# A change to a kernel

A Trainium2 kernel in raw Bass for eight cores. Each change is traced through the code before it is run; then its result is given, and at the end why.

## The inputs

From the reference program:

~~~python
kernel_name = 'mk_conv_seq_d2_conv_nchw256_258f44'
~~~

The reference program's inputs, by name, type and shape, before any split over the cores:

~~~text
x: float32 [4, 256, 64, 64]
L0_conv_theta_w: float32 [128, 256]
L0_conv_theta_b: float32 [128]
L0_conv_phi_w: float32 [128, 256]
L0_conv_phi_b: float32 [128]
L0_conv_g_w: float32 [128, 256]
L0_conv_g_b: float32 [128]
L0_conv_w_w: float32 [256, 128]
L0_conv_w_b: float32 [256]
L0_conv_gamma: float32 [256]
L0_conv_beta: float32 [256]
L1_conv_theta_w: float32 [32, 256]
L1_conv_theta_b: float32 [32]
L1_conv_phi_w: float32 [32, 256]
L1_conv_phi_b: float32 [32]
L1_conv_g_w: float32 [128, 256]
L1_conv_g_b: float32 [128]
L1_conv_out_w: float32 [256, 128]
L1_conv_out_b: float32 [256]
L1_conv_gamma: float32 [1]
~~~

## The kernel

This version passes the check below. Parts that the changes do not touch are left out, as marked.

~~~python
from contextlib import ExitStack
import concourse.bass as bass
from concourse import mybir
F32 = mybir.dt.float32
F32R = mybir.dt.float32r
ALU = mybir.AluOpType
ACT = mybir.ActivationFunctionType
AX = mybir.AxisListType
CORES = 8
P = 128
B, C, HW = 4, 256, 4096
W_IMG = 64
KT = C // P
CH = 512
NC = HW // CH
NP = B * NC
# ... lines 17 to 19 left out
NT = NC * B // CORES
D = C // 8
DV = C // 2
W1 = 2 * D + DV
# ... lines 24 to 31 left out
BN_EPS = 1e-5
EXP_LN_SET = 6
# ... lines 34 to 46 stand in the diff
WEIGHT_X_STEP = PROJECTIONS[PROJECTIONS.index(("tp", NC - 1)) + 1]
BANKS_P = 4
# ... lines 49 to 51 left out
    return next((m for m in range(1, NT) if shift_step(m) == s), None)
W_GH, W_GL = 0, KT * DV
W_TA = W_GL + KT * DV
W_SET = W_TA + KT * P
# ... lines 56 to 67 stand in the diff
        def sem(name):
            return ctx.enter_context(nc.semaphore(name))
        with nc.sbuf_tensor("xl", [P, NC, 2, KT, CH], F32) as xl_t:
# ... lines 71 to 73 left out
            pass
        xs_t = sb("xs", [P, NC, 2, KT, CH], F32R)
# ... lines 76 to 111 stand in the diff
              nc.sbuf_tensor("xT", [P, XTR, TL, XW], F32R) as xT_t):
            pass
        theta4 = sb("theta4", [P, NT, CH], F32R)
# ... lines 115 to 120 left out
        y_t = sb("y", [P, NT, 2, CH], F32R)
# ... lines 122 to 125 left out
        psum = ctx.enter_context(nc.psum_tensor("psum", [P, 8, 512], F32))
# ... lines 127 to 131 left out
            return psum[:, B_STEP] if m == 0 else psum[:, B_STEP + 1]
        xin = [sem(f"xin{i}") for i in range(XRING)]
# ... lines 134 to 148 stand in the diff
        w1_hi, w1_lo = sem("w1_hi"), sem("w1_lo")
        wy_mm, wy_hi, wy_lo = sem("wy_mm"), sem("wy_hi"), sem("wy_lo")
        vt_high, vt_parts = sem("vt_high"), sem("vt_parts")
        vx_mm, vx_hi, vx_lo = sem("vx_mm"), sem("vx_hi"), sem("vx_lo")
        xadd_in = [sem(f"xadd_in{i}") for i in range(2)]
        w_mm, w_sum, w_hi, w_lo = sem("w_mm"), sem("w_sum"), sem("w_hi"), sem("w_lo")
# ... lines 155 to 161 stand in the diff
        one_rows = sem("one_rows")
        g_mm, g_raw, g_bias = sem("g_mm"), sem("g_raw"), sem("g_bias")
        gt_mm, gt_hi, gt_lo = sem("gt_mm"), sem("gt_hi"), sem("gt_lo")
        e1_mm, mx, ex1, ln_done = sem("e1_mm"), sem("mx"), sem("ex1"), sem("ln_done")
        sh_all, sh_hi, sh_two = sem("sh_all"), sem("sh_hi"), sem("sh_two")
        sh_mm, sh_row = sem("sh_mm"), sem("sh_row")
        e2_mm, ex2, pt_hi, pt_lo = sem("e2_mm"), sem("ex2"), sem("pt_hi"), sem("pt_lo")
        pv_mm, o_hi, o_lo = sem("pv_mm"), sem("o_hi"), sem("o_lo")
        y_mm, y_ev, stored = sem("y_mm"), sem("y_ev"), [sem(f"stored{m}") for m in range(KT)]
# ... lines 171 to 183 left out
        def xs(p):
            return xs_t[:, p]
        def xl(p):
            return xl_t[:, p, 1]
        def smc(off, n=1, parts=P):
            return sm[0:parts, off:off + n]
# ... lines 190 to 193 left out
        def tp_bank(p):
            return bank("tp", p)
# ... lines 196 to 201 left out
        def y_bank(t, m):
            return m if t == NT - 1 else B_Y
        def pooled(ap):
# ... lines 205 to 217 stand in the diff
            for n in range(NP):
                b, c = divmod(n, NC)
# ... lines 220 to 226 left out
                if 0 <= n - EARLY_CONSTS_FROM < len(early_consts):
                    sp.dma_start(*early_consts[n - EARLY_CONSTS_FROM]).then_inc(consts, 16)
                if 0 <= n - LATE_CONSTS_FROM < len(late_consts):
                    sp.dma_start(*late_consts[n - LATE_CONSTS_FROM]).then_inc(consts_late, 16)
# ... lines 231 to 233 left out
            for m in range(NT):
                sp.wait_ge(th_hi, m + 1)
                sp.dma_start(theta4[2 * D:3 * D, m].bitcast(F32), theta4[0:D, m].bitcast(F32)).then_inc(th4[m], 16)
# ... lines 237 to 246 left out
            for m in range(KT):
                sp.wait_ge(stored[m], 16 * NT)
        @block.gpsimd
# ... lines 250 to 269 stand in the diff
                part = slice(p * PCH, (p + 1) * PCH)
                pool.wait_ge(phi_hi, p + 1)
                nc.gpsimd.tensor_scalar(phi4[0:D, part], phib[D:2 * D, p % 2], 1.0, 1.0, ALU.mult, ALU.mult).then_inc(phi_two, 1)
                pool.wait_ge(phi_two, p + 1)
                nc.gpsimd.tensor_tensor(phi4[2 * D:3 * D, part], phib[D:2 * D, p % 2], phi4[D:2 * D, part], ALU.subtract).then_inc(phi_lo, 1)
# ... lines 275 to 277 left out
            def probs_hi(s):
# ... lines 279 to 281 left out
                nc.gpsimd.tensor_scalar(pT[:, s % PRING, 0], expT[:, s % PRING], 1.0, 1.0, ALU.mult, ALU.mult).then_inc(pt_hi, 1)
# ... lines 283 to 285 left out
        def _(act):
            def gram_out(b):
                act.wait_ge(gram_mm, NC * (b + 1))
                if b >= 2:
                    act.wait_ge(mid_ev, DVE_RESULTS * (b - 2) + 1)
                for m in range(KT):
# ... lines 292 to 308 stand in the diff
            for n in range(NP):
                if n == 0:
                    for h in range(2):
                        act.wait_ge(xin_first[h], 16)
                        nc.scalar.copy(xT_hi(0)[:, half(h)], xt_in[:, 0, half(h)]).then_inc(tr_hi, 1)
                    continue
                act.wait_ge(xin[n % XRING], chunk_in(n))
                if n >= XTR:
                    act.wait_ge(gram_mm, n - XTR + 1)
# ... lines 318 to 360 stand in the diff
            def weight_g_hi():
                act.wait_ge(w_sum, 2)
# ... lines 363 to 369 stand in the diff
                if p == 0:
                    act.wait_ge(bias_ev, 1)
                nc.scalar.activation(theta4[0:D, p], psum[0:D, tp_bank(p)], ACT.Identity, bias=smc(S_BT, 1, D)).then_inc(th_hi, 1)
# ... lines 373 to 454 left out
        def _(pe):
            def split_product(o, wh, wl, vh, vl, start, stop):
                nc.tensor.matmul(o, wh, vh, start=start, stop=False)
                nc.tensor.matmul(o, wl, vh, start=False, stop=False)
                return nc.tensor.matmul(o, wh, vl, start=False, stop=stop)
            def gram(n):
# ... lines 461 to 463 left out
                else:
                    pe.wait_ge(ones_set, 1)
                if c == 0 and b >= 2:
                    pe.wait_ge(gram_ev, b - 1)
                for t in range(TL):
# ... lines 469 to 473 left out
                    nc.tensor.matmul(gram_bank(b, GRAM_C)[:, 0:SYMW], own[:, 0:P], own[:, 0:SYMW], start=first, stop=last)
                    nc.tensor.matmul(gram_bank(b, GRAM_A)[:, 0:SYMW], low[:, 0:P], own[:, 0:SYMW], start=first, stop=False)
# ... lines 476 to 600 stand in the diff
                for m in range(KT):
                    for k in range(KT):
                        ins = nc.tensor.matmul(psum[:, at, m * W1 + cols.start:m * W1 + cols.stop], a_s[:, k, m * P:(m + 1) * P],
                                               sw1_s[:, k, cols], start=(k == 0), stop=(k == KT - 1))
                ins.then_inc(w_mm, 1)
# ... lines 606 to 622 stand in the diff
                    pe.wait_ge(wy_lo, 1)
# ... lines 624 to 630 stand in the diff
                for k in range(KT):
                    w = wk(W_TA, P)[:, k]
                    ins = split_product(psum[0:2 * D, tp_bank(p)], w[:, 0:2 * D], w[:, 2 * D:4 * D], x_p[:, 0, k], x_p[:, 1, k],
                                        k == 0, k == KT - 1)
                ins.then_inc(th_mm, 1)
# ... lines 636 to 643 stand in the diff
                                        k == 0, k == KT - 1)
                ins.then_inc(g_mm, 1)
            def turn_g(p):
                pe.wait_ge(g_bias, p + 1)
                nc.tensor.transpose(psum[:, g_bank(p), 0:P], gpool[:, p % GPRING], ident[:]).then_inc(gt_mm, 1)
# ... lines 649 to 773 left out
        def _(dve):
            tt, ts, stt, cp = nc.vector.tensor_tensor, nc.vector.tensor_scalar, nc.vector.scalar_tensor_tensor, nc.vector.tensor_copy
            steps = [0]
            def then(ins):
                steps[0] += 1
                ins.then_inc(chain, 1)
                dve.wait_ge(chain, steps[0])
            def gram_sum(b):
                dve.wait_ge(gram_hl, b + 1)
                s, low = s1[:, b % 2], hl[:, b % 2]
# ... lines 784 to 827 stand in the diff
            for n in range(NP):
                b, c = divmod(n, NC)
                if n == 0:
                    for h in range(2):
                        dve.wait_ge(tr_hi, h + 1)
                        tt(xT_lo(0)[:, half(h)], xt_in[:, 0, half(h)], xT_hi(0)[:, half(h)], ALU.subtract).then_inc(tr_lo, 1)
                    continue
                dve.wait_ge(tr_hi, n + 2)
                tt(xT_lo(n), xt_in[:, n % XRING], xT_hi(n), ALU.subtract).then_inc(tr_lo, 1)
# ... lines 837 to 884 stand in the diff
            then(stt(h, r, -0.5, r, ALU.mult, ALU.mult))
            then(tt(h, h, v, ALU.mult))
            then(stt(r, h, 1.5, smc(S_RG, KT), ALU.add, ALU.mult))
            for cols in (slice(DV, W1), slice(0, DV)):
# ... lines 889 to 906 stand in the diff
                tt(w32[:, :, cols], o[:, :, cols], w1T_s[:, :, cols], ALU.add).then_inc(w_sum, 1)
            def weight_tp_lo():
                dve.wait_ge(w_hi, 1)
                tt(wk(W_TA, P)[:, :, 2 * D:4 * D], w32[:, :, DV:W1], wk(W_TA, P)[:, :, 0:2 * D], ALU.subtract).then_inc(w_lo, 1)
            def weight_g_lo():
# ... lines 912 to 918 stand in the diff
            def weight_x_lo():
                dve.wait_ge(wx_hi, 1)
                tt(wxl[:], psum[:, 2, 0:C], wxh[:], ALU.subtract).then_inc(wx_lo, 1)
            def y_out(t, m):
# ... lines 923 to 926 left out
                stt(ostage[:, m], psum[:, y_bank(t, m)], smc(S_FB + m), xadd[:, t % 2, m], ALU.add, ALU.add).then_inc(y_ev, 1)
            def theta_lo(p):
                dve.wait_ge(th_hi, p + 1)
                stt(theta4[D:2 * D, p], psum[0:D, tp_bank(p)], smc(S_BT, 1, D), theta4[0:D, p], ALU.add, ALU.subtract).then_inc(th_lo, 1)
# ... lines 931 to 1008 left out
def kernel(**inputs):
# ... lines 1010 to 1012 left out
    def a(name):
        return np.asarray(inputs[name])
    def tiles(w):
        return np.ascontiguousarray(w.reshape(KT, P, -1).transpose(1, 0, 2))
# ... lines 1017 to 1020 left out
    btp = np.zeros((P, 1), f)
# ... lines 1022 to 1029 stand in the diff
        "w1T": tiles(np.concatenate([a("L1_conv_g_w"), a("L1_conv_theta_w"), a("L1_conv_phi_w")]).T),
        "woT": np.ascontiguousarray(a("L1_conv_out_w").T),
# ... lines 1032 to 1056 left out
~~~

## The check

Each version is built for the chip and then run in the instruction-level simulator with its race detector on. The run must end, and the outputs must be finite and agree with the reference within bounds. A version can fail by a data race, a semaphore race, a deadlock, NaN or inf, wrong values, a read of memory that it has not written, or a refusal by the build. The simulator fills memory that was never written with NaN and refuses most reads of bytes that still belong to an earlier tile. The race detector takes semaphore waits and drains, with what follows from them, as order. Queue order serves between TensorE's matmuls and transposes, except in the row-tile case below; on another engine it does not order a compute instruction's write after an earlier compute instruction's read, whatever the distance. It also counts as data races, when nothing orders them, two engines on one PSUM bank and 32-partition quadrant, reads included; two matmuls from different row tiles of one tiling mode into one bank and quadrant; and two Pool instructions in which different Q7 cores both read or both write the same 16 partitions, the cores being counted from each operand's start partition. A wait on an engine's compute instruction covers its earlier compute instructions. Most reads of SBUF or PSUM bytes last written under another tensor's name are refused, padding included.

## Change 1, to the kernel above

~~~diff
--- before.py
+++ after.py
@@ -34,13 +34,12 @@
 XRING = 8
 XTR = 6
 X_LOADS = {20: 0, 22: 1, 24: 2, 26: 3, 27: 4, 28: 5, 30: 6, 31: 7}
-X_SPLITS = {19: 0, 23: 1, 27: 2, 30: 3}
+X_SPLITS = {19: (0,), 21: (1,), 23: (2,), 27: (3,), 29: (4,), 30: (5,), 31: (6, 7)}
 EARLY_CONSTS_FROM, LATE_CONSTS_FROM = 2, 16
-Q_CHUNK = 8
-FIRST_STAGE, STAGE_STEP = 1, 2
-OWN_A_CHUNK = 2 * NC + FIRST_STAGE + 3 * STAGE_STEP
+FIRST_STAGE, STAGE_STEP = 1, 1
 LEAD = 2
-DVE_X_SPLITS = 4
+OWN_Y_EARLY = {30: 0, 31: 1}
+LATE_SPLITS = 24
 GPRING = 4
 PROJECTED = "ttttttttgggggggg"
 PROJECTIONS = [("tp" if kind == "t" else "g", PROJECTED[:i].count(kind)) for i, kind in enumerate(PROJECTED)]
@@ -56,12 +55,17 @@
 XW = 2 * C + 2
 SYMW = C + 2
 GRAM_A, GRAM_B, GRAM_C = 0, 1, 2
-S_M, S_VAR, S_RT, S_S, S_H, S_CW, S_D, S_FB, S_GB, S_BT, S_BG, S_ONE, S_YV, S_RG, S_V, S_EPS, S_W = \
-    0, 8, 10, 12, 14, 16, 20, 22, 24, 26, 27, 28, 29, 31, 33, 35, 36
+S_VAR, S_RT, S_S, S_H, S_CW, S_D, S_FB, S_GB, S_BT, S_BG, S_RG, S_V, S_EPS, S_W = \
+    0, 2, 4, 6, 8, 12, 14, 16, 18, 19, 20, 22, 24, 26
 V_WB, V_GAM, V_BETA, V_BO, V_BTP, V_BG, V_G, V_BP, V_W = 0, 2, 4, 6, 8, 9, 10, 11, 12
-SYM, TEE, VEE, GRAM_VEE, COV, STAGES = 0, 1, 2, 3, 4, 5
+SYM, TEE, KAY, ZEE, COV, STAGES = 0, 1, 2, 3, 4, 5
 DVE_RESULTS = STAGES - 1
-def nonlocal_then_attention(nc, xT_in, x, wp, wgT, wtb, wwT, ww, w1T, woT, bgB, cols, eye, out):
+SIGNS = (1.0, 1.0, 1.0, -1.0, 1.0, -1.0 / B)
+NX = len(SIGNS)
+U_W = 2 * B + 1
+COV_W = U_W + DV
+ALL_W = COV_W + U_W + 2
+def nonlocal_then_attention(nc, xT_in, x, wpT, wgtT, wtb, wwT, ww, w1T, woT, bgB, cols, eye, out):
     with ExitStack() as ctx:
         def sb(name, shape, dt=F32):
             return ctx.enter_context(nc.sbuf_tensor(name, shape, dt))
@@ -76,36 +80,28 @@
         wset = sb("wset", [P, W_SET], F32R)
         woh, wol = sb("woh", [P, C], F32R), sb("wol", [P, C], F32R)
         ident = sb("ident", [P, P])
-        zero_bp, zero_m = sb("zero_bp", [P, P]), sb("zero_m", [P, KT, P])
-        zero_q, zero_r = sb("zero_q", [P, KT, P]), sb("zero_r", [P, P])
         sm = sb("sm", [P, S_W])
         vc = sb("vc", [P, V_W])
-        one = sb("one", [P, 1])
-        wp_s, wgT_s = sb("wp", [P, C]), sb("wgT", [P, KT, DV])
+        wpT_s, wgtT_s = sb("wpT", [P, KT, DV]), sb("wgtT", [P, KT, C])
         wtb_s, wwT_s = sb("wtb", [P, C + 1]), sb("wwT", [P, C])
-        ww_s, w1T_s = sb("ww", [P, KT, DV]), sb("w1T", [P, KT, W1])
+        ww_s, w1T_s = sb("ww", [P, KT, DV + U_W]), sb("w1T", [P, KT, W1])
         wo_s, bgB_s = sb("wo", [P, C]), sb("bgB", [P, DV])
-        q_s, r_s = sb("q", [P, KT, C]), sb("r", [P, C + 1])
+        r_s = sb("r", [P, KT, DV + NX])
         s1 = sb("s1", [P, 2, KT, SYMW])
         hl = sb("hl", [P, 2, KT, SYMW])
         e_s, t1_s = sb("e", [P, KT, C]), sb("t1", [P, KT, DV])
-        vt_s, evt_s = sb("vt", [P, KT, DV]), sb("evt", [P, KT, DV])
-        gb_s = sb("gb", [P, DV])
-        vc_row, vc_own = sb("vc_row", [P, DV]), sb("vc_own", [P, DV])
-        vm_row, vm_neg = sb("vm_row", [P, DV]), sb("vm_neg", [P, DV])
-        y_own, dev_row = sb("y_own", [P, DV]), sb("dev_row", [P, DV])
-        dev_sum, dev_mean = sb("dev_sum", [P, DV]), sb("dev_mean", [P, DV])
-        y_mean = sb("y_mean", [P, DV])
-        cov = sb("cov", [P, DV])
+        k_s = sb("k", [P, DV])
+        st_s, z_s = sb("st", [P, DV + NX]), sb("z", [P, DV + NX + 1])
+        signs, theta_bias = sb("signs", [P, NX]), sb("theta_bias", [P, NX])
+        offs, minus_own = sb("offs", [P, 2, 3]), sb("minus_own", [P, 2])
+        covu = sb("covu", [P, 2, COV_W])
         v_s, a_s = sb("v", [P, C]), sb("a", [P, KT, C])
         vt_hi, vt_lo = sb("vt_hi", [P, KT, DV], F32R), sb("vt_lo", [P, KT, DV], F32R)
         sww_s = sb("sww", [P, KT, DV])
         w1_parts = sb("w1_parts", [P, KT, 4 * D], F32R)
         wy_parts = sb("wy_parts", [P, 4 * D], F32R)
-        pre_row, pre_sum = sb("pre_row", [P, DV]), sb("pre_sum", [P, DV])
-        pre_mean, pre_y = sb("pre_mean", [P, DV]), sb("pre_y", [P, DV])
         wxh, wxl = sb("wxh", [P, C], F32R), sb("wxl", [P, C], F32R)
-        junk = sb("junk", [P, KT, DV])
+        junk = sb("junk", [P, KT, DV + U_W])
         sw1_s, w32 = sb("sw1", [P, KT, W1]), sb("w32", [P, KT, W1])
         gwo = sb("gwo", [P, C])
         with (nc.sbuf_tensor("in_ring", [P, XRING, TL, C], F32) as xt_in,
@@ -134,15 +130,15 @@
         xin_first = [sem(f"xin_first{h}") for h in range(2)]
         consts, consts_late = sem("consts"), sem("consts_late")
         tr_hi, tr_lo = sem("tr_hi"), sem("tr_lo")
-        ones_set, bp_set = sem("ones_set"), sem("bp_set")
-        q_mm, q_ev = sem("q_mm"), sem("q_ev")
+        ones_set, signs_set, biases_set = sem("ones_set"), sem("signs_set"), sem("biases_set")
         gram_mm, gram_hl, gram_ev = sem("gram_mm"), sem("gram_hl"), sem("gram_ev")
         mid_mm = sem("mid_mm")
         mid_ev = sem("mid_ev")
-        vee_out, gram_vee_out = sem("vee_out"), sem("gram_vee_out")
+        theta_mm, theta_out = sem("theta_mm"), sem("theta_out")
+        s_theta_mm, s_theta_out, z_out, z_cols = sem("s_theta_mm"), sem("s_theta_out"), sem("z_out"), sem("z_cols")
         own_mm, own_ev = sem("own_mm"), sem("own_ev")
         chain = sem("chain")
-        var_mm, col_ev, cw_mm = sem("var_mm"), sem("col_ev"), sem("cw_mm")
+        var_mm = sem("var_mm")
         variance, root = sem("variance"), sem("root")
         d_ready, bias_mm, bias_ev = sem("d_ready"), sem("bias_mm"), sem("bias_ev")
         sw_ready, sww_ready = sem("sw_ready"), sem("sww_ready")
@@ -155,7 +151,7 @@
         wx_mm, wx_hi, wx_lo = sem("wx_mm"), sem("wx_hi"), sem("wx_lo")
         wo_done = sem("wo_done")
         xst = [sem(f"xst{i}") for i in range(NC)]
-        xs_hi, xs_lo, xs_lo_pool = sem("xs_hi"), sem("xs_lo"), sem("xs_lo_pool")
+        xs_hi, xs_lo = sem("xs_hi"), sem("xs_lo")
         th_mm, th_hi, th_lo = sem("th_mm"), sem("th_hi"), sem("th_lo")
         th4 = [sem(f"th4_{i}") for i in range(NT)]
         phi_pool, phi_hi, phi_two, phi_lo = sem("phi_pool"), sem("phi_hi"), sem("phi_two"), sem("phi_lo")
@@ -205,13 +201,15 @@
             return ap.rearrange("p (r i c j) -> p r c i j", i=2, j=2, c=W_IMG // 2)
         def pool_grid(ap):
             return ap.rearrange("p (r c) -> p r c", c=W_IMG // 2)
-        early_consts = ((vc[:], cols), (wp_s[:], wp), (wtb_s[:], wtb), (ident[:], eye), (wgT_s[:], wgT), (bgB_s[:], bgB))
-        late_consts = ((wwT_s[:], wwT), (ww_s[:], ww), (w1T_s[:], w1T), (wo_s[:], woT))
+        early_consts = ((vc[:], cols), (wpT_s[:], wpT), (wtb_s[:], wtb), (ident[:], eye), (wgtT_s[:], wgtT), (bgB_s[:], bgB))
+        late_consts = ((wwT_s[:], wwT), (ww_s[:, :, 0:DV], ww), (w1T_s[:], w1T), (wo_s[:], woT))
         def stages_at(n):
             return [(b, stage) for b in range(B) for stage in range(STAGES) if NC * (b + 1) + FIRST_STAGE + STAGE_STEP * stage == n]
-        FILLS = {(B - 2, GRAM_VEE): 0, (B - 1, SYM): 1, (B - 1, TEE): 2, (B - 1, VEE): 3}
-        def stages_from(n):
-            return [at for later in range(n, NP + STAGE_STEP * STAGES + FIRST_STAGE) for at in stages_at(later)]
+        def own_bank(t):
+            return psum[:, (4, 2, 3, 5)[t]]
+        covu_flat = covu[:].rearrange("p s c -> p (s c)")
+        def u_at(b):
+            return covu[:, :, 2 * b:2 * b + 3]
         block = ctx.enter_context(nc.Block())
         @block.sync
         def _(sp):
@@ -250,20 +248,20 @@
         def _(pool):
             nc.gpsimd.memset(xT_t[:, :, :, C:C + 2].bitcast(F32), 1.0).then_inc(ones_set, 1)
             nc.gpsimd.memset(smc(S_EPS), BN_EPS)
-            nc.gpsimd.memset(one[:], 1.0)
-            nc.gpsimd.memset(zero_m[:], 0.0)
-            nc.gpsimd.memset(zero_q[:], 0.0)
-            nc.gpsimd.memset(zero_r[:], 0.0)
-            nc.gpsimd.memset(zero_bp[:], 0.0).then_inc(ones_set, 1)
-            pool.wait_ge(ones_set, 2)
+            for i, sign in enumerate(SIGNS):
+                nc.gpsimd.memset(signs[:, i:i + 1], sign)
+                ins = nc.gpsimd.memset(theta_bias[:, i:i + 1], sign if i % 3 else 0.0)
+            nc.gpsimd.memset(offs[:], 0.0).then_inc(signs_set, 1)
+            pool.wait_ge(signs_set, 1)
             pool.wait_ge(consts, 16 * len(early_consts))
-            nc.gpsimd.tensor_copy(zero_bp[:, 0:1], vc[:, V_BP:V_BP + 1]).then_inc(bp_set, 1)
-            for p in range(DVE_X_SPLITS, NC):
-                pool.wait_ge(xs_hi, p + 1)
-                nc.gpsimd.tensor_tensor(xs(p)[:, 1], xl(p), xs(p)[:, 0], ALU.subtract).then_inc(xs_lo_pool, 1)
+            nc.gpsimd.tensor_copy(z_s[:, DV + NX:DV + NX + 1], wtb_s[:, C:C + 1])
+            nc.gpsimd.tensor_scalar(theta_bias[:], theta_bias[:], wtb_s[:, C:C + 1], None, ALU.mult).then_inc(biases_set, 1)
+            pool.wait_ge(biases_set, 1)
+            for b in range(B):
+                pool.wait_ge(s_theta_out, b + 1)
+                nc.gpsimd.tensor_tensor(z_s[:, DV:DV + NX], st_s[:, DV:DV + NX], theta_bias[:], ALU.add).then_inc(z_cols, 1)
             pool.wait_ge(gram_mm, NP)
             pool.wait_ge(tr_lo, NP + 1)
-            pool.wait_ge(xs_lo_pool, NC - DVE_X_SPLITS)
             nc.gpsimd.memset(phi4[3 * D:3 * D + 2].bitcast(F32), 1.0).then_inc(one_rows, 1)
             pool.wait_ge(one_rows, 1)
             def keys_out(p):
@@ -292,17 +290,27 @@
                     ins = nc.scalar.activation(hl[:, b % 2, m], gram_bank(b, (GRAM_A, GRAM_B)[m])[:, 0:SYMW], ACT.Copy, scale=1.0 / HW)
                 ins.then_inc(gram_hl, 1)
             def image_out(b, stage):
-                act.wait_ge(mid_mm, STAGES * b + stage + 1)
-                if stage == VEE:
-                    if b == 0:
-                        nc.scalar.copy(vt_hi[:], psum[:, 0, 0:C].rearrange("p (k n) -> p k n", k=KT)).then_inc(vt_high, 1)
-                    if b == 1:
-                        act.wait_ge(vt_parts, 1)
-                    nc.scalar.copy(vt_s[:], psum[:, 0, 0:C].rearrange("p (k n) -> p k n", k=KT))
-                    nc.scalar.copy(vc_own[:] if b == 0 else vc_row[:], psum[:, 0, C:C + P]).then_inc(vee_out, 1)
-                else:
-                    nc.scalar.copy(evt_s[:], psum[:, 1, 0:C].rearrange("p (k n) -> p k n", k=KT))
-                    nc.scalar.copy(vm_row[:], psum[:, 1, C:C + P]).then_inc(gram_vee_out, 1)
+                if stage == TEE:
+                    act.wait_ge(theta_mm, b + 1)
+                    nc.scalar.copy(r_s[:, :, 0:DV], psum[:, 0, 0:C].rearrange("p (k n) -> p k n", k=KT)).then_inc(theta_out, 1)
+                elif stage == KAY:
+                    act.wait_ge(s_theta_mm, b + 1)
+                    if b >= 1:
+                        act.wait_ge(z_cols, b)
+                    nc.scalar.copy(st_s[:], psum[:, 0, C:C + P + NX]).then_inc(s_theta_out, 1)
+                elif stage == ZEE:
+                    act.wait_ge(mid_mm, STAGES * b + ZEE + 1)
+                    nc.scalar.copy(z_s[:, 0:DV], psum[:, 1, 0:DV]).then_inc(z_out, 1)
+            def own_v_out():
+                act.wait_ge(own_mm, 1)
+                nc.scalar.copy(vt_hi[:], psum[:, 1, 0:C].rearrange("p (k n) -> p k n", k=KT)).then_inc(vt_high, 1)
+                nc.scalar.copy(v_s[:], psum[:, 1, C:2 * C]).then_inc(own_ev, 1)
+            def own_a_out():
+                act.wait_ge(own_mm, 2)
+                nc.scalar.copy(a_s[:], psum[:, 1].rearrange("p (k n) -> p k n", k=KT)).then_inc(own_ev, 1)
+            def own_y_hi(t):
+                act.wait_ge(vx_mm, t + 1)
+                nc.scalar.copy(y_t[:, t, 0], own_bank(t)).then_inc(vx_hi, 1)
             def split_hi(p):
                 act.wait_ge(xst[p], 16)
                 nc.scalar.copy(xs(p)[:, 0], xl(p)).then_inc(xs_hi, 1)
@@ -318,43 +326,31 @@
                 nc.scalar.copy(xT_hi(n), xt_in[:, n % XRING]).then_inc(tr_hi, 1)
                 if n % NC == FIRST_STAGE and n > NC:
                     gram_out(n // NC - 1)
-                if n == Q_CHUNK + LEAD:
-                    act.wait_ge(q_mm, 1)
-                    nc.scalar.copy(q_s[:], psum[:, 0].rearrange("p (k n) -> p k n", k=KT))
-                    act.wait_ge(ones_set, 2)
-                    nc.scalar.copy(zero_q[:, :, 0], psum[:, 1, 0:KT])
-                    nc.scalar.copy(zero_r[:, 0:1], psum[:, 1, KT + C:KT + C + 1])
-                    nc.scalar.copy(r_s[:], psum[:, 1, KT:KT + C + 1]).then_inc(q_ev, 1)
                 for b, stage in stages_at(n - LEAD):
-                    if stage in (VEE, GRAM_VEE):
-                        image_out(b, stage)
-                    if (b, stage) == (0, GRAM_VEE):
-                        act.wait_ge(own_mm, 1)
-                        nc.scalar.copy(v_s[:], psum[:, 0, 0:C]).then_inc(own_ev, 1)
-                if n == OWN_A_CHUNK + LEAD:
-                    act.wait_ge(own_mm, 2)
-                    nc.scalar.copy(a_s[:], psum[:, 0].rearrange("p (k n) -> p k n", k=KT)).then_inc(own_ev, 1)
-                if n in X_SPLITS:
-                    split_hi(X_SPLITS[n])
+                    image_out(b, stage)
+                    if (b, stage) == (0, COV):
+                        own_v_out()
+                    if (b, stage) == (1, COV):
+                        own_a_out()
+                if n == LATE_SPLITS:
+                    act.wait_ge(consts_late, 16 * len(late_consts))
+                    nc.scalar.copy(w1_parts[:, :, 0:2 * D], w1T_s[:, :, DV:W1]).then_inc(w1_hi, 1)
+                for p in X_SPLITS.get(n, ()):
+                    split_hi(p)
+            own_y_hi(0)
             gram_out(B - 1)
-            for b, stage in stages_from(NP - LEAD):
-                if stage in (VEE, GRAM_VEE):
-                    image_out(b, stage)
-                if (b, stage) in FILLS:
-                    t = FILLS[b, stage]
-                    if t == 0:
-                        act.wait_ge(consts_late, 16 * len(late_consts))
-                        nc.scalar.copy(w1_parts[:, :, 0:2 * D], w1T_s[:, :, DV:W1]).then_inc(w1_hi, 1)
-                    act.wait_ge(vx_mm, t + 1)
-                    nc.scalar.copy(y_t[:, t, 0], psum[:, tp_bank(t)]).then_inc(vx_hi, 1)
-                    if t < NT - 1:
-                        split_hi(DVE_X_SPLITS + t)
-            split_hi(NC - 1)
+            own_y_hi(1)
+            image_out(B - 1, SYM)
+            own_y_hi(2)
+            image_out(B - 1, TEE)
+            own_y_hi(3)
+            image_out(B - 1, KAY)
+            image_out(B - 1, ZEE)
             act.wait_ge(variance, 1)
             nc.scalar.activation(smc(S_RT, KT), smc(S_VAR, KT), ACT.Sqrt, bias=smc(S_EPS), scale=1.0 / B).then_inc(root, 1)
             nc.scalar.add_instruction(mybir.InstLoadActFuncSet(name=nc.get_next_instruction_name(), act_func_set_id=EXP_LN_SET))
             act.wait_ge(wy_mm, 1)
-            nc.scalar.copy(wy_parts[:, 0:2 * D], psum[:, 0, 0:2 * D]).then_inc(wy_hi, 1)
+            nc.scalar.copy(wy_parts[:, 0:2 * D], psum[:, 1, 448:448 + 2 * D]).then_inc(wy_hi, 1)
             def weight_tp_hi():
                 act.wait_ge(w_sum, 1)
                 nc.scalar.copy(wk(W_TA, P)[:, :, 0:2 * D], w32[:, :, DV:W1]).then_inc(w_hi, 1)
@@ -363,7 +359,7 @@
                 nc.scalar.copy(wk(W_GH, DV), w32[:, :, 0:DV]).then_inc(w_hi, 1)
             def scaled_w():
                 for m in range(KT):
-                    ins = nc.scalar.activation(sww_s[:, m], ww_s[:, m], ACT.Copy, scale=smc(S_S + m))
+                    ins = nc.scalar.activation(sww_s[:, m], ww_s[:, m, 0:DV], ACT.Copy, scale=smc(S_S + m))
                 ins.then_inc(sww_ready, 1)
             def theta_hi(p):
                 act.wait_ge(th_mm, p + 1)
@@ -476,125 +472,102 @@
                     nc.tensor.matmul(gram_bank(b, GRAM_B)[:, 0:SYMW], low[:, P:2 * P], own[:, 0:SYMW], start=first, stop=last)
                     ins = nc.tensor.matmul(gram_bank(b, GRAM_A)[:, SYMW:SYMW + P + 2], own[:, P:2 * P], own[:, P:SYMW], start=False, stop=last)
                 ins.then_inc(gram_mm, 1)
-            def theta_phi_product():
-                pe.wait_ge(consts, 16 * len(early_consts))
-                pe.wait_ge(bp_set, 1)
-                for m in range(KT):
-                    nc.tensor.matmul(psum[:, 0, m * C:(m + 1) * C], wp_s[:, m * P:(m + 1) * P], wtb_s[:, 0:C], start=True, stop=True)
-                    nc.tensor.matmul(psum[:, 1, m:m + 1], wp_s[:, m * P:(m + 1) * P], wtb_s[:, C:C + 1], start=True, stop=True)
-                nc.tensor.matmul(psum[:, 1, KT:KT + C + 1], zero_bp[:], wtb_s[:], start=True, stop=True).then_inc(q_mm, 1)
             def image_product(b, stage):
                 if stage == SYM:
-                    if b == 0:
-                        pe.wait_ge(q_ev, 1)
-                    else:
-                        pe.wait_ge(vee_out, b)
-                        pe.wait_ge(mid_ev, DVE_RESULTS * b - 1)
-                        if b <= 2:
-                            pe.wait_ge(own_ev, b)
-                elif stage == GRAM_VEE:
-                    pe.wait_ge(vee_out, b + 1)
-                else:
-                    pe.wait_ge(mid_ev, DVE_RESULTS * b + (TEE if stage == TEE else VEE))
-                    if stage == COV:
-                        pe.wait_ge(gram_vee_out, b + 1)
-                        if b >= 1:
-                            pe.wait_ge(mid_ev, DVE_RESULTS * b)
-                if stage == SYM:
                     pe.wait_ge(gram_hl, b + 1)
+                    if b >= 1:
+                        pe.wait_ge(mid_ev, DVE_RESULTS * b)
                     for m, k in ((0, 0), (0, 1), (1, 1)):
                         nc.tensor.transpose(psum[:, 0, m * C + k * P:m * C + (k + 1) * P], hl[:, b % 2, k, m * P:(m + 1) * P], ident[:])
                     pe.wait_ge(gram_ev, b + 1)
-                    ins = nc.tensor.transpose(psum[:, 0, C:C + P], s1[:, b % 2, 0, P:2 * P], ident[:])
+                    nc.tensor.transpose(psum[:, 0, C:C + P], s1[:, b % 2, 0, P:2 * P], ident[:]).then_inc(mid_mm, 1)
                 elif stage == TEE:
+                    if b == 1:
+                        pe.wait_ge(vt_parts, 1)
+                    if 1 <= b <= 2:
+                        pe.wait_ge(own_ev, b)
+                    for k in range(KT):
+                        nc.tensor.matmul(psum[:, 1, C:C + P], s1[:, b % 2, k, C:C + 1].to_broadcast([P, P]), wgtT_s[:, k, 0:DV],
+                                         start=(k == 0), stop=False)
+                    nc.tensor.matmul(psum[:, 1, C:C + P], ident[:], bgB_s[:], start=False, stop=True)
+                    pe.wait_ge(mid_ev, DVE_RESULTS * b + 1)
                     for m in range(KT):
                         for k in range(KT):
-                            nc.tensor.matmul(psum[:, 1, m * P:(m + 1) * P], e_s[:, k, m * P:(m + 1) * P], wgT_s[:, k],
-                                             start=(k == 0), stop=(k == KT - 1))
-                    for k in range(KT):
-                        ins = nc.tensor.matmul(psum[:, 1, C:C + P], zero_m[:, k], wgT_s[:, k], start=(k == 0), stop=(k == KT - 1))
-                elif stage == VEE:
+                            ins = nc.tensor.matmul(psum[:, 1, m * P:(m + 1) * P], e_s[:, k, m * P:(m + 1) * P], wgtT_s[:, k, 0:DV],
+                                                   start=(k == 0), stop=(k == KT - 1))
+                    ins.then_inc(mid_mm, 1)
                     for m in range(KT):
                         for k in range(KT):
-                            nc.tensor.matmul(psum[:, 0, m * P:(m + 1) * P], q_s[:, k, m * P:(m + 1) * P], t1_s[:, k], start=(k == 0), stop=False)
-                        nc.tensor.matmul(psum[:, 0, m * P:(m + 1) * P], r_s[:, m * P:(m + 1) * P], gb_s[:], start=False, stop=True)
+                            ins = nc.tensor.matmul(psum[:, 0, m * P:(m + 1) * P], e_s[:, k, m * P:(m + 1) * P], wgtT_s[:, k, DV:C],
+                                                   start=(k == 0), stop=(k == KT - 1))
+                    ins.then_inc(theta_mm, 1)
+                elif stage == KAY:
+                    pe.wait_ge(mid_ev, DVE_RESULTS * b + 2)
                     for k in range(KT):
-                        nc.tensor.matmul(psum[:, 0, C:C + P], zero_q[:, k], t1_s[:, k], start=(k == 0), stop=False)
-                    ins = nc.tensor.matmul(psum[:, 0, C:C + P], zero_r[:], gb_s[:], start=False, stop=True)
-                elif stage == GRAM_VEE:
-                    for m in range(KT):
-                        for k in range(KT):
-                            nc.tensor.matmul(psum[:, 1, m * P:(m + 1) * P], e_s[:, k, m * P:(m + 1) * P], vt_s[:, k],
-                                             start=(k == 0), stop=(k == KT - 1))
+                        ins = nc.tensor.matmul(psum[:, 1, 3 * P:4 * P], wpT_s[:, k], t1_s[:, k], start=(k == 0), stop=(k == KT - 1))
+                    ins.then_inc(mid_mm, 1)
+                    pe.wait_ge(theta_out, b + 1)
                     for k in range(KT):
-                        ins = nc.tensor.matmul(psum[:, 1, C:C + P], zero_m[:, k], vt_s[:, k], start=(k == 0), stop=(k == KT - 1))
+                        ins = nc.tensor.matmul(psum[:, 0, C:C + P + NX], wgtT_s[:, k, DV:C], r_s[:, k], start=(k == 0), stop=(k == KT - 1))
+                    ins.then_inc(s_theta_mm, 1)
+                elif stage == ZEE:
+                    pe.wait_ge(s_theta_out, b + 1)
+                    pe.wait_ge(mid_ev, DVE_RESULTS * b + 3)
+                    nc.tensor.matmul(psum[:, 1, 0:P], st_s[:, 0:DV], k_s[:], start=True, stop=True).then_inc(mid_mm, 1)
                 else:
-                    at = psum[:, 1, C + P:2 * C]
-                    for k in range(KT):
-                        nc.tensor.matmul(at, evt_s[:, k], vt_s[:, k], start=(k == 0), stop=False)
-                    pe.wait_ge(mid_ev, DVE_RESULTS * b + COV - 1)
-                    ins = nc.tensor.matmul(at, vm_neg[:], vm_row[:], start=False, stop=(b == 0))
-                    if b >= 1:
-                        ins = nc.tensor.matmul(at, dev_row[:], dev_row[:], start=False, stop=(b < B - 1))
-                    if b == B - 1:
-                        ins = nc.tensor.matmul(at, dev_mean[:], dev_sum[:], start=False, stop=True)
-                ins.then_inc(mid_mm, 1)
+                    pe.wait_ge(z_cols, b + 1)
+                    pe.wait_ge(z_out, b + 1)
+                    if b == 0:
+                        pe.wait_ge(biases_set, 1)
+                    nc.tensor.matmul(psum[:, 0, 0:P + NX + 1], k_s[:], z_s[:], start=True, stop=True).then_inc(mid_mm, 1)
             def own_v():
-                for k in range(KT):
-                    ins = nc.tensor.transpose(psum[:, 0, k * P:(k + 1) * P], vt_s[:, k], ident[:])
-                ins.then_inc(own_mm, 1)
+                for m in range(KT):
+                    nc.tensor.matmul(psum[:, 1, m * P:(m + 1) * P], wtb_s[:, m * P:(m + 1) * P], k_s[:], start=True, stop=True)
+                nc.tensor.matmul(psum[:, 1, C:2 * C], k_s[:], wtb_s[:, 0:C], start=True, stop=True).then_inc(own_mm, 1)
             def own_a():
-                pe.wait_ge(own_ev, 1)
-                pe.wait_ge(mid_ev, DVE_RESULTS)
                 pe.wait_ge(consts_late, 16 * len(late_consts))
                 for m in range(KT):
-                    ins = nc.tensor.matmul(psum[:, 0, m * C:(m + 1) * C], wwT_s[:, m * P:(m + 1) * P], v_s[:], start=True, stop=True)
+                    ins = nc.tensor.matmul(psum[:, 1, m * C:(m + 1) * C], wwT_s[:, m * P:(m + 1) * P], v_s[:], start=True, stop=True)
                 ins.then_inc(own_mm, 1)
             def own_y(t):
                 pe.wait_ge(xs_lo, t + 1)
                 pe.wait_ge(vt_parts, 1)
                 for k in range(KT):
-                    ins = split_product(psum[:, tp_bank(t)], vt_hi[:, k], vt_lo[:, k], xs(t)[:, 0, k], xs(t)[:, 1, k], k == 0, k == KT - 1)
+                    ins = split_product(own_bank(t), vt_hi[:, k], vt_lo[:, k], xs(t)[:, 0, k], xs(t)[:, 1, k], k == 0, k == KT - 1)
                 ins.then_inc(vx_mm, 1)
             for n in range(NP):
                 gram(n)
-                if n == Q_CHUNK:
-                    theta_phi_product()
                 for b, stage in stages_at(n):
                     image_product(b, stage)
-                    if n == OWN_A_CHUNK:
+                    if (b, stage) == (0, COV):
+                        own_v()
+                    if (b, stage) == (1, COV):
                         own_a()
-                    if (b, stage) == (0, GRAM_VEE):
-                        own_v()
-                    if (b, stage) in FILLS:
-                        own_y(FILLS[b, stage])
+                if n in OWN_Y_EARLY:
+                    own_y(OWN_Y_EARLY[n])
             def project_first(p, k):
                 if p == 0 and k == 0:
                     pe.wait_ge(w1_lo, 1)
-                if k == 0:
-                    pe.wait_ge(vx_lo, p + 1)
+                if p <= 1 and k == 0:
+                    pe.wait_ge(vx_lo, 1 if p == 0 else NT)
                 w = w1_parts[:, k]
                 split_product(psum[0:2 * D, tp_bank(p)], w[:, 0:2 * D], w[:, 2 * D:4 * D], xs(p)[:, 0, k], xs(p)[:, 1, k], k == 0, False)
             first_parts = iter([(p, k) for p in range(NT) for k in range(KT)])
-            for b, stage in stages_from(NP):
-                image_product(b, stage)
-                if (b, stage) in FILLS:
-                    own_y(FILLS[b, stage])
-                if (b, stage) == (B - 1, GRAM_VEE):
-                    project_first(*next(first_parts))
-                    project_first(*next(first_parts))
-            for i, row in enumerate((vc_own, y_mean)):
-                ins = nc.tensor.matmul(psum[:, 1, i:i + 1], row[:], one[:], start=True, stop=True)
-            ins.then_inc(cw_mm, 1)
+            image_product(B - 1, SYM)
+            own_y(2)
+            image_product(B - 1, TEE)
+            own_y(3)
+            image_product(B - 1, KAY)
+            project_first(*next(first_parts))
+            image_product(B - 1, ZEE)
+            project_first(*next(first_parts))
+            image_product(B - 1, COV)
             project_first(*next(first_parts))
             pe.wait_ge(mid_ev, DVE_RESULTS * B)
             for m in range(KT):
-                ins = nc.tensor.matmul(psum[:, 0, m * P:(m + 1) * P], wwT_s[:, m * P:(m + 1) * P], cov[:], start=True, stop=True)
+                ins = nc.tensor.matmul(psum[:, 0, m * C:m * C + ALL_W], wwT_s[:, m * P:(m + 1) * P], covu_flat[:, 0:ALL_W],
+                                       start=True, stop=True)
             ins.then_inc(var_mm, 1)
-            pe.wait_ge(col_ev, 1)
-            for m in range(KT):
-                ins = nc.tensor.matmul(psum[:, 1, 4 + 2 * m:6 + 2 * m], wwT_s[:, m * P:(m + 1) * P], smc(S_YV, 2), start=True, stop=True)
-            ins.then_inc(cw_mm, 1)
             for part in first_parts:
                 project_first(*part)
             def weight_product(at, cols):
@@ -606,17 +579,17 @@
             pe.wait_ge(sw_ready, 1)
             pe.wait_ge(variance, 1)
             for k in range(KT):
-                ins = nc.tensor.matmul(psum[:, 0, 0:2 * D], ww_s[:, k], sw1_s[:, k, DV:W1], start=(k == 0), stop=(k == KT - 1))
+                ins = nc.tensor.matmul(psum[:, 1, 448:448 + 2 * D], ww_s[:, k, 0:DV], sw1_s[:, k, DV:W1], start=(k == 0), stop=(k == KT - 1))
             ins.then_inc(wy_mm, 1)
             pe.wait_ge(sw_ready, 2)
             weight_product(2, slice(DV, W1))
             pe.wait_ge(d_ready, 1)
             for k in range(KT):
-                ins = nc.tensor.matmul(psum[0:2 * D, 1, 16:17], w1T_s[:, k, DV:W1], smc(S_D + k), start=(k == 0), stop=(k == KT - 1))
+                ins = nc.tensor.matmul(psum[0:2 * D, 0, 500:501], w1T_s[:, k, DV:W1], smc(S_D + k), start=(k == 0), stop=(k == KT - 1))
             ins.then_inc(bias_mm, 1)
             def bias_g_product():
                 for k in range(KT):
-                    ins = nc.tensor.matmul(psum[:, 0, P:P + 1], w1T_s[:, k, 0:DV], smc(S_D + k), start=(k == 0), stop=(k == KT - 1))
+                    ins = nc.tensor.matmul(psum[:, 1, P:P + 1], w1T_s[:, k, 0:DV], smc(S_D + k), start=(k == 0), stop=(k == KT - 1))
                 ins.then_inc(bias_mm, 1)
             def project_second(p):
                 if p == 0:
@@ -624,7 +597,7 @@
                 split_product(psum[0:2 * D, tp_bank(p)], wy_parts[:, 0:2 * D], wy_parts[:, 2 * D:4 * D], y_t[:, p, 0], y_t[:, p, 1],
                               False, True).then_inc(th_mm, 1)
             def project_theta(p):
-                pe.wait_ge(xs_lo_pool, p - DVE_X_SPLITS + 1)
+                pe.wait_ge(xs_lo, p + 1)
                 if p == NT:
                     pe.wait_ge(w_lo, 1)
                 x_p = xs(p)
@@ -636,8 +609,7 @@
             def project_g(p):
                 if p == 0:
                     pe.wait_ge(w_lo, 2)
-                if p >= DVE_X_SPLITS:
-                    pe.wait_ge(xs_lo_pool, p - DVE_X_SPLITS + 1)
+                pe.wait_ge(xs_lo, p + 1)
                 x_p = xs(p)
                 for k in range(KT):
                     ins = split_product(psum[:, g_bank(p)], wk(W_GH, DV)[:, k], wk(W_GL, DV)[:, k], x_p[:, 0, k], x_p[:, 1, k],
@@ -784,44 +756,45 @@
                 stt(s[:, 0], gram_bank(b, GRAM_C)[:, 0:SYMW], 1.0 / HW, low[:, 0], ALU.mult, ALU.add)
                 stt(s[:, 1, P:SYMW], gram_bank(b, GRAM_A)[:, SYMW:SYMW + P + 2], 1.0 / HW, low[:, 1, P:SYMW], ALU.mult, ALU.add)
                 cp(s[:, 1, 0:P], low[:, 1, 0:P]).then_inc(gram_ev, 1)
+                if b == 0:
+                    dve.wait_ge(signs_set, 1)
+                dve.wait_ge(gram_ev, b + 1)
+                for k in range(KT):
+                    ts(r_s[:, k, DV:DV + NX], signs[:], s[:, k, C:C + 1], None, ALU.mult)
             def image_result(b, stage):
-                if stage != GRAM_VEE:
-                    dve.wait_ge(mid_mm, STAGES * b + stage + 1)
+                if stage == ZEE:
+                    return
+                dve.wait_ge(mid_mm, STAGES * b + stage + 1)
+                mean = s1[:, b % 2, :, C:C + 1]
                 if stage == SYM:
-                    if b == 0:
-                        dve.wait_ge(ones_set, 2)
-                    cp(smc(S_M + KT * b, KT), s1[:, b % 2, :, C])
-                    cp(zero_m[:, :, 0], s1[:, b % 2, :, C])
                     ins = tt(e_s[:], psum[:, 0].rearrange("p (k n) -> p k n", k=KT), s1[:, b % 2, :, 0:C], ALU.add)
                 elif stage == TEE:
                     for m in range(KT):
-                        stt(t1_s[:, m], bgB_s[:], smc(S_M + KT * b + m), psum[:, 1, m * P:(m + 1) * P], ALU.mult, ALU.add)
-                    ins = tt(gb_s[:], psum[:, 1, C:C + P], bgB_s[:], ALU.add)
-                elif stage == GRAM_VEE:
-                    dve.wait_ge(gram_vee_out, b + 1)
-                    ins = ts(vm_neg[:], vm_row[:], -1.0, None, ALU.mult)
+                        ins = stt(t1_s[:, m], bgB_s[:], mean[:, m], psum[:, 1, m * P:(m + 1) * P], ALU.mult, ALU.add)
+                elif stage == KAY:
+                    ins = stt(k_s[:], psum[:, 1, C:C + P], vc[:, V_BP:V_BP + 1], psum[:, 1, 3 * P:4 * P], ALU.mult, ALU.add)
+                else:
+                    columns = psum[:, 0, P:P + NX].rearrange("p (s c) -> p s c", s=2)
                     if b == 0:
-                        ins = tt(y_own[:], vm_row[:], vc_own[:], ALU.add)
+                        cp(covu[:, 1, U_W:U_W + 2], psum[:, 0, P + 1:P + NX + 1:NX - 1])
+                        then(tt(u_at(0), columns, offs[:], ALU.add))
+                        ins = cp(covu[:, 0, U_W:COV_W], psum[:, 0, 0:P])
                     else:
-                        tt(dev_row[:], vm_row[:], pre_row[:], ALU.add)
-                        ins = tt(dev_sum[:], vm_row[:], pre_row[:] if b == 1 else pre_sum[:], ALU.add)
-                    if b == B - 1:
-                        stt(dev_mean[:], vm_row[:], -1.0 / B, pre_mean[:], ALU.mult, ALU.add)
-                        ins = stt(y_mean[:], vm_row[:], 1.0 / B, pre_y[:], ALU.mult, ALU.add)
-                else:
-                    if b == 0:
-                        ins = cp(cov[:], psum[:, 1, C + P:2 * C])
-                    else:
-                        ins = tt(cov[:], psum[:, 1, C + P:2 * C], cov[:], ALU.add)
+                        tt(u_at(b), columns, offs[:], ALU.add).then_inc(chain, 1)
+                        steps[0] += 1
+                        ins = tt(covu[:, 0, U_W:COV_W], psum[:, 0, 0:P], covu[:, 0, U_W:COV_W], ALU.add)
                 ins.then_inc(mid_ev, 1)
-            def mean_rows(b):
-                dve.wait_ge(vee_out, b + 1)
-                then(tt(pre_row[:], vc_row[:], y_own[:], ALU.subtract))
-                if b >= 2:
-                    then(tt(pre_sum[:], dev_sum[:], pre_row[:], ALU.add))
-                if b == B - 1:
-                    then(ts(pre_mean[:], pre_sum[:], -1.0 / B, None, ALU.mult))
-                    then(tt(pre_y[:], y_own[:], pre_mean[:], ALU.subtract))
+                if stage == COV and b == 0:
+                    ts(minus_own[:], covu[:, :, 2], -1.0, None, ALU.mult)
+                    then(ts(offs[:, :, 1:3], covu[:, :, 1:3], -1.0, None, ALU.mult))
+                    then(nc.vector.memset(covu[:, :, 1], 0.0))
+                elif stage == COV and b < B - 1:
+                    dve.wait_ge(chain, steps[0])
+                    then(tt(offs[:, :, 2], covu[:, :, 2 * b + 2], minus_own[:], ALU.add))
+            def own_v_lo():
+                dve.wait_ge(vt_high, 1)
+                dve.wait_ge(own_ev, 1)
+                tt(vt_lo[:], psum[:, 1, 0:C].rearrange("p (k n) -> p k n", k=KT), vt_hi[:], ALU.subtract).then_inc(vt_parts, 1)
             def split_x(p):
                 dve.wait_ge(xs_hi, p + 1)
                 tt(xs(p)[:, 1], xl(p), xs(p)[:, 0], ALU.subtract).then_inc(xs_lo, 1)
@@ -837,48 +810,46 @@
                 if b >= 1 and c == FIRST_STAGE:
                     gram_sum(b - 1)
                 for done, stage in stages_at(n - LEAD):
-                    if stage != VEE:
-                        image_result(done, stage)
-                    elif done >= 1:
-                        mean_rows(done)
-                    if (done, stage) == (0, GRAM_VEE):
-                        dve.wait_ge(vt_high, 1)
-                        tt(vt_lo[:], vt_s[:], vt_hi[:], ALU.subtract).then_inc(vt_parts, 1)
-                if n in X_SPLITS:
-                    split_x(X_SPLITS[n])
-            gram_sum(B - 1)
-            def own_y_lo(t):
-                dve.wait_ge(vx_hi, t + 1)
-                tt(y_t[:, t, 1], psum[:, tp_bank(t)], y_t[:, t, 0], ALU.subtract).then_inc(vx_lo, 1)
-            for b, stage in stages_from(NP - LEAD):
-                if stage != VEE:
-                    image_result(b, stage)
-                else:
-                    mean_rows(b)
-                if (b, stage) == (B - 1, GRAM_VEE):
-                    dve.wait_ge(cw_mm, 1)
-                    cp(smc(S_YV, 2), psum[:, 1, 0:2]).then_inc(col_ev, 1)
-                if (b, stage) == (B - 2, COV):
-                    own_y_lo(0)
-                elif b == B - 1 and stage in (TEE, VEE):
-                    own_y_lo(stage)
-                elif (b, stage) == (B - 1, COV):
-                    own_y_lo(NT - 1)
-                if (b, stage) == (B - 1, SYM):
+                    image_result(done, stage)
+                    if (done, stage) == (0, COV):
+                        own_v_lo()
+                if n == LATE_SPLITS:
                     dve.wait_ge(consts_late, 16 * len(late_consts))
                     then(ts(gwo[:], wo_s[:], vc[:, V_G:V_G + 1], None, ALU.mult))
                     then(cp(woh[:], gwo[:]))
                     tt(wol[:], gwo[:], woh[:], ALU.subtract).then_inc(wo_done, 1)
                     dve.wait_ge(w1_hi, 1)
                     tt(w1_parts[:, :, 2 * D:4 * D], w1T_s[:, :, DV:W1], w1_parts[:, :, 0:2 * D], ALU.subtract).then_inc(w1_lo, 1)
+                for p in X_SPLITS.get(n, ()):
+                    split_x(p)
+            def own_y_lo(t):
+                dve.wait_ge(vx_hi, t + 1)
+                tt(y_t[:, t, 1], own_bank(t), y_t[:, t, 0], ALU.subtract).then_inc(vx_lo, 1)
+            own_y_lo(0)
+            gram_sum(B - 1)
+            image_result(B - 1, SYM)
+            own_y_lo(1)
+            image_result(B - 1, TEE)
+            own_y_lo(2)
+            image_result(B - 1, KAY)
+            own_y_lo(3)
+            image_result(B - 1, COV)
             dve.wait_ge(var_mm, 1)
+            products = psum[:, 0].rearrange("p (k n) -> p k n", k=KT)
+            then(cp(ww_s[:, :, DV:DV + U_W], products[:, :, 0:U_W]))
             for m in range(KT):
-                ins = nc.vector.tensor_tensor_reduce(out=junk[:, m], in0=psum[:, 0, m * P:(m + 1) * P], in1=ww_s[:, m], scale=1.0,
+                ins = nc.vector.tensor_tensor_reduce(out=junk[:, m], in0=products[:, m, U_W:U_W + DV + U_W], in1=ww_s[:, m], scale=1.0,
                                                      scalar=0.0, op0=ALU.mult, op1=ALU.add, accum_out=smc(S_VAR + m))
             ins.then_inc(variance, 1)
             dve.wait_ge(variance, 1)
             v, r, h = smc(S_V, KT), smc(S_S, KT), smc(S_H, KT)
             ts(v, smc(S_VAR, KT), 1.0 / B, BN_EPS, ALU.mult, ALU.add)
+            cw = smc(S_CW, 2 * KT).rearrange("p (m j) -> p m j", m=KT)
+            for m in range(KT):
+                ins = ts(cw[:, m], products[:, m, ALL_W - 2:ALL_W], vc[:, V_WB + m:V_WB + m + 1], None, ALU.add)
+            then(ins)
+            then(tt(smc(S_D, KT), cw[:, :, 1], cw[:, :, 0], ALU.subtract))
+            then(stt(smc(S_D, KT), products[:, :, U_W - 1], -1.0 / B, smc(S_D, KT), ALU.mult, ALU.add))
             dve.wait_ge(root, 1)
             then(nc.vector.reciprocal(r, smc(S_RT, KT)))
             tt(smc(S_RG, KT), r, vc[:, V_GAM:V_GAM + KT], ALU.mult)
@@ -889,18 +860,12 @@
                 for m in range(KT):
                     ins = ts(sw1_s[:, m, cols], w1T_s[:, m, cols], smc(S_S + m), None, ALU.mult)
                 ins.then_inc(sw_ready, 1)
-            dve.wait_ge(cw_mm, 2)
-            cw = smc(S_CW, 2 * KT).rearrange("p (m j) -> p m j", m=KT)
-            for m in range(KT):
-                ins = ts(cw[:, m], psum[:, 1, 4 + 2 * m:6 + 2 * m], vc[:, V_WB + m:V_WB + m + 1], None, ALU.add)
-            then(ins)
-            then(tt(smc(S_D, KT), cw[:, :, 0], cw[:, :, 1], ALU.subtract))
             dve.wait_ge(wy_hi, 1)
-            tt(wy_parts[:, 2 * D:4 * D], psum[:, 0, 0:2 * D], wy_parts[:, 0:2 * D], ALU.subtract).then_inc(wy_lo, 1)
+            tt(wy_parts[:, 2 * D:4 * D], psum[:, 1, 448:448 + 2 * D], wy_parts[:, 0:2 * D], ALU.subtract).then_inc(wy_lo, 1)
             then(tt(smc(S_D, KT), smc(S_D, KT), smc(S_S, KT), ALU.mult))
             tt(smc(S_D, KT), smc(S_D, KT), vc[:, V_BETA:V_BETA + KT], ALU.add).then_inc(d_ready, 1)
             dve.wait_ge(bias_mm, 1)
-            ts(smc(S_BT, 1, 2 * D), psum[0:2 * D, 1, 16:17], vc[0:2 * D, V_BTP:V_BTP + 1], None, ALU.add).then_inc(bias_ev, 1)
+            ts(smc(S_BT, 1, 2 * D), psum[0:2 * D, 0, 500:501], vc[0:2 * D, V_BTP:V_BTP + 1], None, ALU.add).then_inc(bias_ev, 1)
             def weight_sum(i, cols):
                 dve.wait_ge(w_mm, i + 1)
                 o = psum[:, 2 + i, 0:KT * W1].rearrange("p (k n) -> p k n", k=KT)
@@ -912,7 +877,7 @@
                 dve.wait_ge(w_hi, 2)
                 tt(wk(W_GL, DV), w32[:, :, 0:DV], wk(W_GH, DV), ALU.subtract).then_inc(w_lo, 1)
                 dve.wait_ge(bias_mm, 2)
-                ts(smc(S_BG), psum[:, 0, P:P + 1], vc[:, V_BG:V_BG + 1], None, ALU.add).then_inc(bias_ev, 1)
+                ts(smc(S_BG), psum[:, 1, P:P + 1], vc[:, V_BG:V_BG + 1], None, ALU.add).then_inc(bias_ev, 1)
             def output_bias():
                 then(ts(smc(S_GB, KT), vc[:, V_BO:V_BO + KT], vc[:, V_G:V_G + 1], None, ALU.mult))
                 tt(smc(S_FB, KT), smc(S_D, KT), smc(S_GB, KT), ALU.add)
@@ -1022,8 +987,8 @@
     btp[0:D, 0] = a("L1_conv_theta_b")
     btp[D:2 * D, 0] = a("L1_conv_phi_b")
     shared = {
-        "wp": a("L0_conv_phi_w"),
-        "wgT": tiles(a("L0_conv_g_w").T),
+        "wpT": tiles(a("L0_conv_phi_w").T),
+        "wgtT": tiles(np.concatenate([a("L0_conv_g_w"), a("L0_conv_theta_w")]).T),
         "wtb": np.concatenate([a("L0_conv_theta_w"), a("L0_conv_theta_b").reshape(-1, 1)], 1),
         "wwT": np.ascontiguousarray(a("L0_conv_w_w").T),
         "ww": tiles(a("L0_conv_w_w")),
~~~

### Trace

1. Hunks in order.
 - Constants: `X_SPLITS` becomes tuples, `STAGE_STEP` is 1, `OWN_Y_EARLY` and `LATE_SPLITS` are new, and the `S_*` offsets are packed.
 - Stages become SYM, TEE, KAY, ZEE, COV, with `SIGNS`, `NX`=6, `U_W`=9, `COV_W`=137, `ALL_W`=148.
 - Buffers: the zero_*, q, vt, mean-row and pre_* tensors go. `k_s`, `st_s`, `z_s`, `signs`, `theta_bias`, `offs`, `minus_own` and `covu` come; `wpT_s`/`wgtT_s` replace `wp_s`/`wgT_s`.
 - Semaphores: q_mm, bp_set, vee_out, col_ev, cw_mm and xs_lo_pool go. signs_set, biases_set, theta_*, s_theta_* and z_* come.
 - Pool: memsets, a bias product, `z_cols`; its x splits go.
 - ACT: image_out, own copies, splits.
 - PE: `theta_phi_product` goes, image_product is rewritten, own_y uses `own_bank`.
 - DVE: gram_sum, image_result, variance and bias tail.
 - Host: transposed weights.

2. Stage schedule. SYM of image 0 is at n=8+1=9, then TEE 10, KAY 11, ZEE 12, COV 13; results come two chunks later (11..15). Image 1 runs 17..21, image 2 25..29 with COV's result at 31, image 3 after the loop. `mid_mm` gets 5 per image. `mid_ev` gets 4 (SYM, TEE, KAY, COV), since `if stage == ZEE: return` skips one. PE waits `DVE_RESULTS * b + 1`, `+ 2` and `+ 3` therefore name SYM, TEE and KAY. The counts agree.

3. Bank 0. SYM(b) follows `pe.wait_ge(mid_ev, DVE_RESULTS * b)`, so DVE's COV read is over. Theta products write it after mid_ev 4b+1. `s_theta` follows `theta_out`. COV follows `z_cols`, which follows `s_theta_out`. Each write comes after the other engine's read.

4. Bank 1. KAY's write waits for mid_ev 4b+2, ZEE's for 4b+3, and COV waits `z_out`. `own_v` at n=13 then writes it; ACT reads, increments own_ev, and DVE reads only after `dve.wait_ge(own_ev, 1)`. TEE(1) waits vt_parts 1 and own_ev 1, TEE(2) waits own_ev 2. No collision appears.

5. Late banks. `own_bank` gives 4, 2, 3, 5. gram_bank's and bank's bodies are left out, so their numbers are not asserted. SYM(2) at n=25 has waited gram_hl 3 and gram_ev 3 before own_y(0) at 30. SYM(3) has waited gram_ev 4 before own_y(3). `project_first(1, 0)` waits vx_lo 4.

6. Splits. ACT and DVE walk the same p order 0..7, so `xs_lo` reaches 8. own_y(0) needs 1, supplied at n=19. After the loop ACT's four own_y_hi calls interleave with image 3 in PE's order; DVE's own_y_lo(0) follows own_y_hi(0). No wait cycle is visible.

7. `covu` on DVE. b=0 writes u columns 0..2, b=1 2..4, b=2 4..6, b=3 6..8; rereads of columns 1, 2, 4 and 6 sit behind `then` or `dve.wait_ge(chain, steps[0])`. The flat slice 0:148 ends at covu[:,1,10]; columns 9 and 10 of row 1 come from the stepped copy of psum 129 and 134. Everything read is written.

8. `st_s`, `z_s`, `r_s`. ACT rewrites st_s after s_theta_mm b+1 and z_cols b, hence after ZEE(b-1) and Pool's read. Pool's z_s write follows s_theta_out b+1, which follows PE's COV(b-1). r_s's sign columns are rewritten in gram_sum(b), after DVE has waited for COV(b-1). These are ordered.

9. Operand legality of KAY: `stt(k_s[:], psum[:, 1, C:C + P], vc[:, V_BP:V_BP + 1], psum[:, 1, 3 * P:4 * P], ...)`. Both tensor inputs, columns 256:384 and 384:512 of bank 1, are in PSUM. The Trainium skill's PSUM page says a VectorE instruction may take at most one tensor input from PSUM, and that the second is read as zeros with no error reported. On the chip k_s would lose the whole wpT·t1 term. Whether the builder refuses it or the simulator models it is not shown. This is one real fault, of uncertain detection.

10. Waits that left with removed blocks. `theta_phi_product` held `pe.wait_ge(consts, 16 * len(early_consts))`, run at n=8 before any use of ident on PE. Does the new PE code wait for consts elsewhere? SYM(0) at n=9 does `pe.wait_ge(gram_hl, b + 1)`, then `nc.tensor.transpose(..., ident[:])`. gram_hl comes from ACT after gram_mm. gram_ev comes from DVE's gram_sum; `dve.wait_ge(signs_set, 1)` stands after that increment, and signs_set is raised by Pool before `pool.wait_ge(consts, ...)`.

11. The only printed consts waiter is Pool, which then raises biases_set. PE waits biases_set only at COV(0), n=13. TEE(0) at n=10 already reads wgtT_s and bgB_s. DVE's TEE(0) reads bgB_s, and KAY(0) reads vc; its order runs through PE's mid_mm, which no longer carries consts. KAY(0) on PE reads wpT_s with mid_ev alone. Pool's z_cols for image 0 does follow consts, but only COV consumes it.

12. Can xin waits order these loads? `early_consts` are issued on SP at n=2..7 and increment `consts` only; chunk loads increment their own `xin` semaphores. The DMA page says DMAs on one queue are not ordered in their writes, and that only the full completion semaphore proves landing. A wait on xin for chunk 8 is not a wait on ident's own semaphore, though by the same page each engine's increment lands after its earlier writes, so it may still cover the constants. The hidden lines of gram (461-463, 469-473) are unchanged; whether one names consts cannot be seen, though the removed wait was the one placed where PE first used these constants.

13. Tail. `products` in bank 0 is 2×256 columns; in0 takes 9..145 per m (137 wide) against ww_s of 128+9, matching junk. Column 500 for bias_mm lies in bank 0 after d_ready, itself after DVE's reads of it. wy at bank 1 columns 448.. follows ACT's and DVE's reads. These close.

14. Weighing. The DMA writes of ident, wgtT, bgB, wpT and vc against PE and DVE reads at stages SYM to KAY of image 0 have no `consts` wait in the printed lines. That holds on every schedule, even when the data has long landed. The two-PSUM operand in KAY is a second fault, which a builder check would meet earlier as a refusal, but such a check is not established. The forecast is a data race, first at `ident` in SYM of image 0.

Verdict before the run: it fails with a data race (chance of passing: 13 in 100).

### Result

The version was refused by the build.

~~~text
AssertionError: scalar_tensor_tensor: in0 and in1 cannot both be in PSUM; an instruction reads at most one non-scalar input from PSUM (copy one to SBUF first)
  line 1018, in kernel: nonlocal_then_attention(nc, *args, out)
  line 745, in nonlocal_then_attention: @block.vector
  line 813, in _: image_result(done, stage)
  line 775, in image_result: ins = stt(k_s[:], psum[:, 1, C:C + P], vc[:, V_BP:V_BP + 1], psum[:, 1, 3 * P:4 * P], ALU.mult, ALU.add)
~~~

## Trying a fix

Step 9 found this: the build refuses `scalar_tensor_tensor` because KAY's `in0` and `in1` both lie in PSUM bank 1. Scaling one into `k_s` first costs no buffer. Steps 10 and 11 hold as well, so PE waits for `consts` before `ident` in SYM of image 0.

~~~diff
--- before.py
+++ after.py
@@ -475,4 +475,6 @@
             def image_product(b, stage):
                 if stage == SYM:
+                    if b == 0:
+                        pe.wait_ge(consts, 16 * len(early_consts))
                     pe.wait_ge(gram_hl, b + 1)
                     if b >= 1:
@@ -773,5 +775,6 @@
                         ins = stt(t1_s[:, m], bgB_s[:], mean[:, m], psum[:, 1, m * P:(m + 1) * P], ALU.mult, ALU.add)
                 elif stage == KAY:
-                    ins = stt(k_s[:], psum[:, 1, C:C + P], vc[:, V_BP:V_BP + 1], psum[:, 1, 3 * P:4 * P], ALU.mult, ALU.add)
+                    then(ts(k_s[:], psum[:, 1, C:C + P], vc[:, V_BP:V_BP + 1], None, ALU.mult))
+                    ins = tt(k_s[:], psum[:, 1, 3 * P:4 * P], k_s[:], ALU.add)
                 else:
                     columns = psum[:, 0, P:P + NX].rearrange("p (s c) -> p s c", s=2)
~~~

Each instruction now reads one PSUM tensor, and `then` orders the scaled row before the sum. `mid_ev` still rises once, after both reads of bank 1, and `chain` is counted by `steps`. The PE wait also orders the DVE reads of `bgB_s` and `vc` through `mid_mm`, and SP issues those loads by chunk 7, so it cannot deadlock. The risk is what the refusal hid: the stepped PSUM slice in COV, and the swapped banks of the two biases. Chance of passing: 66 in 100.

The patched version failed with a data race.

~~~text
RaceCondition: Serialization hazard (Pool instruction with Q7 core 6 writing SBUF partitions 96-111 then Pool instruction with Q7 core 0 writing SBUF partitions 96-111): the earlier instruction is Pool instruction #26 and engine Pool is only synchronized with Pool instructions through #25 when the current instruction issues; two Q7 cores both reading, or both writing, the same 16 SBUF partitions at the same time can corrupt data and hang the Pool engine (seen on trn2 hardware). Make the Pool engine wait for the earlier instruction's completion before it issues the current one.
Earlier instruction:
I-186 :  PL TensorTensor wait:S[s_theta_out]>=4 out=[dt.float32@z_set+128:[[135, 128], [1, 6]]] in=[dt.float32@st_set+128:[[134, 128], [1, 6]], dt.float32@theta_bias_set:[[6, 128], [1, 6]]] op=AluOpType.add  update:S[z_cols]++1
Current instruction:
[cut]
~~~

### A second try, on top of the first

The refusal is gone; the first try's patch held as far as this run shows, and a fault it hid now appears. The earlier instruction, #26 and I-186, is Pool's last `z_cols` sum: it waits for `s_theta_out` 4 and writes `z_s` from partition 0, so core 6 holds partitions 96-111. The current one is cut. By Pool's order it is likely the `one_rows` memset of `phi4[3 * D:3 * D + 2]`; D is 256 // 8 = 32, so it starts at 96 and core 0 writes there. Neither the wait for `gram_mm` nor that for `tr_lo` covers #26. The change deleted the `xs_lo_pool` wait, which covered Pool's last sum before that memset. A repair must order the memset after #26, whose own semaphore reaches B. Other printed Pool operands before it start at partition 0.

~~~diff
--- before.py
+++ after.py
@@ -263,4 +263,5 @@
             pool.wait_ge(gram_mm, NP)
             pool.wait_ge(tr_lo, NP + 1)
+            pool.wait_ge(z_cols, B)
             nc.gpsimd.memset(phi4[3 * D:3 * D + 2].bitcast(F32), 1.0).then_inc(one_rows, 1)
             pool.wait_ge(one_rows, 1)
~~~

`z_cols` rises once per image, so B is reached exactly when the fourth sum completes, and that covers every earlier Pool instruction. The memset then starts with no core busy. Pool already issued that sum, so the wait cannot deadlock, and `one_rows` still orders what follows. What remains is the later tail, where the bias columns changed banks and left-out lines use the banks next, and the values of the new statistics. Chance of passing: 77 in 100.

The patched version passed the check.

The run confirms that the patches cure both reported faults for the check; the patched version was not run on a chip. KAY gains a DVE instruction and a `chain` wait. The PE wait for `consts` may be surplus. "Steps 10 and 11 hold" is too much: ACT's KAY also waits for `z_cols`. The deleted wait covered an `ALU.subtract` of x, not a "last sum".

## Why change 1 failed

The Trainium skill's PSUM page allows a VectorE instruction one tensor input from PSUM, pointer scalars aside, and the build enforces it; no wait bears on it. Before the change, `gb_s` put the bias row in SBUF. The second fault has its own rule: the Q7 cores are counted from the operand's start partition, and two Pool instructions in which different cores both write, or both read, the same 16 partitions need a completion wait or an explicit drain between them, a hazard that is real on trn2.

On a chip. The build refuses this version, so no program exists and nothing reaches a chip.

The trace in hindsight. Step 9 quoted the guilty line and stated the right rule, but left it as "of uncertain detection", and step 14 placed it second because a builder check "is not established". The check already lists refusal by the build, and a build precedes any simulated access.

Step 14 also claimed a race on `ident` "on every schedule", although step 12 had just said that gram's omitted lines could not be seen. It was possible at most, and no run reported it. The patched version waits for `consts` there, so its pass does not settle the point.

Step 11 is wrong that only COV consumes `z_cols`: ACT does too, at `act.wait_ge(z_cols, b)` in KAY. Step 8 followed the data of `z_s` and found it ordered. No step asked what the removed `xs_lo_pool` wait had done between Pool's own instructions, which is where the second fault lay.

To carry over. When a change rewrites a VectorE instruction, count its PSUM tensor inputs, leaving pointer scalars out. Two of them break the PSUM page's limit whatever the waits, and a refusal by the build is met before any race. When a change removes a Pool wait, compare the start partitions of the Pool operands on either side of it.
